# A change to a kernel

A Trainium2 kernel in raw Bass. Each change is traced through the code before it is run; then its result is given, and at the end why.

## The inputs

From the reference program:

~~~python
kernel_name = 'mk_flamingo_gated_d1_seqx_r8_e6acc1'
~~~

The reference program's inputs, by name, type and shape:

~~~text
x: float32 [16, 56, 128]
ctx_1024: float32 [16, 1500, 128]
mask_BxS2_bf1: bool [16, 1500]
g_xattn: float32 [1]
g_ffn: float32 [1]
L0_xattn_ln1_s: float32 [128]
L0_xattn_ln1_b: float32 [128]
L0_xattn_lnc_s: float32 [128]
L0_xattn_lnc_b: float32 [128]
L0_xattn_Wq: float32 [128, 1024]
L0_xattn_Wkv: float32 [128, 2048]
L0_xattn_null_kv: float32 [2, 64]
L0_xattn_Wo: float32 [1024, 128]
L0_xattn_lno_s: float32 [128]
L0_xattn_lno_b: float32 [128]
L0_ffn_wr: float32 [128, 8]
L0_ffn_br: float32 [8]
L0_ffn_w1: float32 [8, 128, 512]
L0_ffn_b1: float32 [8, 512]
L0_ffn_w2: float32 [8, 512, 128]
L0_ffn_b2: float32 [8, 128]
~~~

## The kernel

This version passes the check below. Parts that the changes do not touch are left out, as marked.

~~~python
import concourse.bass as bass
from concourse import mybir
from contextlib import ExitStack
def gated_cross_attention_moe_kernel(nc, x, ctx, mask, cols, rows, Wq, Wkv, Wo, wr, w1, b1, w2, b2,
                                     ident_f32, ident_f16, out):
    fp32, fp16 = mybir.dt.float32, mybir.dt.float16
    ALU = mybir.AluOpType
    ACT = mybir.ActivationFunctionType
    AX = mybir.AxisListType.X
    B, NQ, D = x.shape
    NKEY = ctx.shape[1]
    INNER = Wq.shape[1]
    H = 16
    DH = INNER // H
    NP = H // 2
    E, _, F = w1.shape
    FC = F // 128
    NC = 12
    CK = NKEY // NC
    R = H * NQ
    HR = R // 2
    RT = R // 128
    KB = NKEY // 3
    NMX = 3 * RT
    TT = 2 * NQ
    NT = B // 2
# ... lines 27 to 30 left out
    HC = NC // 2
# ... lines 32 to 43 left out
    with es:
        def sb(name, shape, dt=fp32):
            return es.enter_context(nc.sbuf_tensor(name, shape, dt))
        def sem(name):
            return es.enter_context(nc.semaphore(name))
        raw = sb("raw", [CK, 2, NC, D])
# ... lines 50 to 52 left out
        zTh = sb("zTh", [D, 2, NKEY], fp16)
        zTl = sb("zTl", [D, 2, NKEY], fp16)
        qh = sb("qh", [D, 2, R], fp16)
# ... lines 56 to 63 left out
        Af = sb("Af", [D, R])
# ... lines 65 to 68 left out
        M = sb("M", [D, H, D])
        st = sb("st", [CK, NC, 6])
# ... lines 71 to 81 left out
        t7 = sb("t7", [128, RT])
        P07 = sb("P07", [128, 2, RT])
# ... lines 84 to 86 left out
        idf = sb("idf", [128, 128])
# ... lines 88 to 96 left out
        nvrep = sb("nvrep", [128, TT])
        NVb = sb("NVb", [TT, D])
        early = sb("early", [128, 3 * INNER])
        Wq_s = early[:, 0:INNER]
        Wkv_s = early[:, INNER:3 * INNER]
# ... lines 102 to 105 left out
        Wo_s = sb("Wo_s", [128, NP, D])
        WqT = sb("WqT", [128, NP, D])
        WkT = sb("WkT", [128, NP, D])
        WvT = sb("WvT", [128, NP, D])
        x_s = sb("x_s", [TT, NT, D])
        y_s = sb("y_s", [TT, NT, D])
        xn = sb("xn", [TT, NT, D])
# ... lines 113 to 121 left out
        b1_s = sb("b1_s", [E * FC, 128])
        b1T = sb("b1T", [128, E * FC])
# ... lines 124 to 130 left out
        onehs = sb("onehs", [TT, NT, E])
        onehT = sb("onehT", [E, NT, TT])
        wst = sb("wst", [D, 2, 2, F])
        wh = sb("wh", [128, E, 2, F], fp16)
        wl = sb("wl", [128, E, 2, F], fp16)
        moe = sb("moe", [TT, NT, D])
        b2s = sb("b2s", [TT, GT, D])
        S = es.enter_context(nc.psum_tensor("S", [128, 4, 512], fp32))
        A = es.enter_context(nc.psum_tensor("A", [128, 2, 512], fp32))
        X = es.enter_context(nc.psum_tensor("X", [128, 2, 512], fp32))
        Xh = X[:, :, :].bitcast(fp16)
# ... lines 142 to 148 stand in the diff
        ld_idh = sem("ld_idh")
        ld_m = sem("ld_m")
        mask_ready = sem("mask_ready")
        ld_ctx = [sem("ld_ctx_even"), sem("ld_ctx_odd")]
# ... lines 153 to 165 left out
        wt_ready = sem("wt_ready")
        wt_copied = sem("wt_copied")
# ... lines 168 to 171 left out
        glo_done = sem("glo_done")
        m_ready = sem("m_ready")
        m_copied = sem("m_copied")
        c0_small = sem("c0_small")
        z0_done = sem("z0_done")
        nv_ready = sem("nv_ready")
        x8_stats = sem("x8_stats")
        x8_small = sem("x8_small")
        xt_in = sem("xt_in")
        xt_ready = sem("xt_ready")
        xt_copied = sem("xt_copied")
# ... lines 183 to 186 left out
        pv_done = sem("pv_done")
        a_copied = sem("a_copied")
        zt_ready = sem("zt_ready")
        zth_copied = sem("zth_copied")
        ztl_copied = sem("ztl_copied")
# ... lines 192 to 199 left out
        t7_done = sem("t7_done")
        p0_done = sem("p0_done")
        mt_ready = sem("mt_ready")
        slot_done = sem("slot_done")
        stats_done = sem("stats_done")
        zc_done = sem("zc_done")
        mb_done = sem("mb_done")
        split1_done = sem("split1_done")
        split2_done = sem("split2_done")
        r_done = sem("r_done")
        an_done = sem("an_done")
# ... lines 211 to 214 left out
        b1_ready = sem("b1_ready")
        b1_copied = sem("b1_copied")
# ... lines 217 to 241 left out
        def waiter(eng, gate):
            def wait_ge(s, value):
                eng.wait_ge(s, value)
                if not isinstance(value, int):
                    eng.sem_inc(gate, 1)
# ... lines 247 to 253 stand in the diff
            return dict(main=b >= 0, prep=b + 1 < B, znext=b + 2 < B, load=b + 3 < B,
                        tail=b >= 1, b_ge2=b >= 2, y=b >= 2 and b % 2 == 0, t0y=b >= 3 and b % 2 == 1,
                        prev=b >= 0, wexp=EXPERTS_SPLIT.get(b, ()), wload=EXPERTS_LOADED.get(b, ()),
                        group=b == B - 1)
        STEADY = [flags(4), flags(5)]
        for f_ in STEADY:
            f_["load"] = True
        def iterate(eng, body, last):
            for b in (-1, 0, 1):
                body(b, b % 2, flags(b))
            with eng.Fori(2, last - 1, 2) as i:
                body(i, 0, STEADY[0])
                body(i + 1, 1, STEADY[1])
            for b in range(last, B):
                body(b, b % 2, flags(b))
        block = es.enter_context(nc.Block())
        @block.sync
        def _(sp):
# ... lines 272 to 280 stand in the diff
            for dst, src in ((wr_s[:, :], wr), (b1_s[:, :], b1.rearrange("e (f p) -> (e f) p", p=128)), (b2_s[:, :], b2)):
                sp.dma_start(dst, src).then_inc(ld_f, 16)
            def load_expert(e):
                if e >= 2:
                    sp.wait_ge(wsplit, e - 1)
                sp.dma_start(wst[:, e % 2, 0, :], w1[e]).then_inc(ld_we[e % 2], 16)
                sp.dma_start(wst[:, e % 2, 1, :].rearrange("p (f d) -> p f d", d=D),
# ... lines 288 to 290 left out
            wait_ge = waiter(sp, sp_gate)
            def move_null(n):
                wait_ge(null_done, 2 * n + 2)
                sp.dma_start(null7[:, :], nullrow[0:1, :].rearrange("o (r t) -> o r t", t=RT)).then_inc(null_in, 16)
            def body(b, p, f):
                if f["load"]:
                    wait_ge(zc_done, b + 2)
                    wait_ge(stats_done, b + 2)
                    sp.dma_start(raw[:, 1 - p], ctx_v[b + 3]).then_inc(ld_ctx[1 - p], 16)
                if f["tail"]:
                    wait_ge(a_copied, b)
                    if f["b_ge2"]:
                        wait_ge(r_done, b - 1)
                    sp.dma_start(S7[:, :], Af[0:1, :].rearrange("o (r t) -> o r t", t=RT)).then_inc(s7_in, 16)
                if f["tail"]:
                    wait_ge(r_done, b)
                    sp.dma_start(r_dram[0, :].rearrange("(r t) -> r t", t=RT), R7[:, :]).then_inc(r_out, 16)
                    wait_ge(r_out, 16 * b)
                    if f["b_ge2"]:
                        wait_ge(an_done, b - 1)
                    sp.dma_start(Rb[:, :], r_dram[0:1, :].partition_broadcast(128)).then_inc(rb_in, 16)
                if f["znext"]:
                    wait_ge(t7_done, b + 2)
                    move_null(b + 2)
                for e in f["wload"]:
                    load_expert(e)
# ... lines 317 to 319 left out
            sp.wait_ge(a_copied, b)
            sp.wait_ge(r_done, b - 1)
            sp.dma_start(S7[:, :], Af[0:1, :].rearrange("o (r t) -> o r t", t=RT)).then_inc(s7_in, 16)
            sp.wait_ge(r_done, b)
            sp.dma_start(r_dram[0, :].rearrange("(r t) -> r t", t=RT), R7[:, :]).then_inc(r_out, 16)
            sp.wait_ge(r_out, 16 * b)
            sp.wait_ge(an_done, b - 1)
            sp.dma_start(Rb[:, :], r_dram[0:1, :].partition_broadcast(128)).then_inc(rb_in, 16)
            for g in range(NG):
                sp.wait_ge(fin_done, g + 1)
                sp.dma_start(out_v[:, g * GT:(g + 1) * GT, :], xn[:, g * GT:(g + 1) * GT, :]).then_inc(out_done, 16)
            sp.wait_ge(out_done, 16 * NG)
        @block.gpsimd
        def _(pool):
            wait_ge = waiter(pool, pool_gate)
            ch = Chain(pool_step, wait_ge)
            def ln_small(s, m, r, t1, t2, eps, done=None):
# ... lines 337 to 346 left out
                ins.then_inc(done, 1) if done else ch.link(ins)
# ... lines 348 to 351 left out
            def centre(p):
                ins = pool.tensor_tensor(zf[:, :, :], raw[:, p], wide(mu[:, :]), ALU.subtract)
                ins.then_inc(zc_done, 1)
# ... lines 355 to 357 left out
            def split(n, p, c0, done):
# ... lines 359 to 363 left out
                pool.tensor_tensor(lo, z, hi, ALU.subtract).then_inc(done, 1)
# ... lines 365 to 383 left out
            pool.wait_ge(stats_done, 1)
# ... lines 385 to 391 left out
            def body(b, p, f):
                if f["prep"] and f["main"]:
                    if f["tail"]:
                        wait_ge(pv_done, NC * b)
                        wait_ge(e_done, NC * b)
                    rows = mbias[:, b + 1, :] if isinstance(b, int) else \
                        mbias[:, :, :].rearrange("p b c -> p (b c)")[:, bass.ds((b + 1) * NC, NC)]
                    pool.tensor_copy(mb[:, 1 - p, :], rows).then_inc(mb_done, 1)
                    split(b + 1, 1 - p, HC, split2_done)
                if f["znext"]:
                    wait_ge(stats_done, b + 3)
                    znorm()
                    wait_ge(split2_done, b + 2)
                    centre(p)
                    wait_ge(zc_done, b + 3)
                    scale()
                    if f["main"]:
                        wait_ge(pv_done, NC * b + HC)
                    split(b + 2, p, 0, split1_done)
                if f["group"]:
                    ln_tiles(2, 1e-6, GT)
                    ln_tiles(3, 1e-5, GT)
                if f["tail"]:
                    wait_ge(rb_in, 16 * b)
                    if f["b_ge2"] and p == 1:
                        wait_ge(y_ready, b - 1)
                    pool.tensor_tensor(An[:, :, 1 - p, :], Af[:, :].rearrange("d (h n) -> d h n", n=NQ),
                                       Rb[:, :].rearrange("d (h n) -> d h n", n=NQ), ALU.mult).then_inc(an_done, 1)
                for e in f["wexp"]:
                    split_expert(e)
# ... lines 422 to 437 left out
            pool.tensor_tensor(An[:, :, 1, :], Af[:, :].rearrange("d (h n) -> d h n", n=NQ),
                               Rb[:, :].rearrange("d (h n) -> d h n", n=NQ), ALU.mult).then_inc(an_done, 1)
# ... lines 440 to 442 left out
        def _(act):
            act.dma_start(cols_s[:, :], cols).then_inc(ld_cols, 16)
            act.dma_start(idf[:, :], ident_f32).then_inc(ld_idf, 16)
            act.dma_start(idh[:, :], ident_f16).then_inc(ld_idh, 16)
            for s in range(6):
                dst = (WqT, WkT, WvT)[s // 2]
                act.wait_ge(wt_ready, s + 1)
                act.activation(dst[:, 4 * (s % 2):4 * (s % 2) + 4, :].rearrange("p t d -> p (t d)"),
                               X[:, s % 2, :], ACT.Copy, scale=ATT_SCALE * W_SCALE if s < 2 else 1.0).then_inc(wt_copied, 1)
            for s in range(4):
                h0 = 8 * (s // 2) + s % 2
                act.wait_ge(g_ready, s + 1)
                act.activation(Gh[:, h0:h0 + 7:2, :], S[:, s, :].rearrange("p (t d) -> p t d", d=D),
                               ACT.Copy).then_inc(ghi_done, 1)
            def xt_copy(i, scale, bias):
                act.wait_ge(xt_ready, i + 1)
                act.activation(xT[:, (i % 2) * GTOK:(i % 2 + 1) * GTOK], (A[:, i] if i < 2 else X[:, 1])[:, 0:GTOK],
                               ACT.Identity, scale=scale, bias=bias).then_inc(xt_copied, 1)
# ... lines 461 to 463 left out
            def exps(b, c, p, between=None):
                k = c % PB
                s = S[0:CK, 2 * (c % 2):2 * (c % 2) + 2, 0:HR]
                act.wait_ge(sim_done, NC * b + c + 1)
                if not (isinstance(b, int) and NC * b + c < PB):
                    act.wait_ge(pv_done, NC * b + c + 1 - PB)
                if c == 0:
                    act.wait_ge(mb_done, b + 1)
                act.activation(s, s, ACT.Exp, bias=mb[:, p, c:c + 1]).then_inc(e_done, 1)
                if between:
# ... lines 474 to 479 stand in the diff
                act.wait_ge(zt_ready, 4 * nb + j + 1)
                act.activation(dst[:, p, c0:c0 + HC * CK].rearrange("p (c k) -> p c k", k=CK),
                               XT[j % 2][:, :, 0:CK], ACT.Copy).then_inc(done, 1)
            def queries(n, p, j, n_ge1):
                act.wait_ge(q_ready, 2 * n + j + 1)
                act.activation(qh[:, p, j * HR:(j + 1) * HR], X[:, j, 0:HR], ACT.Identity,
                               scale=rowmask[:, 0:1], bias=rowbias[:, 0:1]).then_inc(qhi_done, 1)
                if n_ge1 and j == 0:
# ... lines 488 to 513 stand in the diff
                                       .rearrange("o (t r) -> o r t", t=RT), ACT.Copy).then_inc(slot_done, 1)
                        act.wait_ge(t7_done, nb + 1)
# ... lines 516 to 535 stand in the diff
                body(i + 1, 1, STEADY[1])
            body(B - 2, 0, flags(B - 2))
            body(B - 1, 1, flags(B - 1))
            def hidden(g):
                n, f = divmod(g, FC)
                s = S[:, g % 4, 0:GTOK]
                act.wait_ge(h_ready, g + 1)
                act.activation(s, s, ACT.Gelu, scale=1.0 / W_SCALE,
                               bias=b1T[:, FC * (n % E) + f:FC * (n % E) + f + 1]).then_inc(gf_done, 1)
# ... lines 545 to 547 left out
                act.activation(gh[:, n % 2, f, :], s, ACT.Copy).then_inc(gh_done, 1)
            def one_hot_copy(g):
                act.wait_ge(ohT_ready, g + 1)
                act.activation(onehT[:, g * GT:(g + 1) * GT, :].rearrange("e t n -> e (t n)"), X[0:E, 1, 0:GTOK],
                               ACT.Copy).then_inc(ohT_copied, 1)
            def bias2_copy(g):
                act.wait_ge(b2_ready, g + 1)
                if g:
# ... lines 556 to 566 stand in the diff
                if g == 39:
                    one_hot_copy(1)
                if g == 46:
                    bias2_copy(1)
                hidden(g)
        @block.vector
        def _(dve):
            ch = Chain(dve_step, dve.wait_ge)
            def stats(dst, src, n, done):
                for c in range(n):
                    ins = dve.bn_stats(dst[:, c, :], src[:, c, :])
                ins.then_inc(done, 1)
# ... lines 579 to 582 left out
            def apply_norm(i, dst, src, n, done):
                dve.wait_ge(x8_small, i + 1)
                ch.link(dve.tensor_tensor(dst, src, wide8(mu8[:, 0:n], n), ALU.subtract))
                ins = dve.tensor_tensor(dst, dst, wide8(rs8[:, 0:n], n), ALU.mult)
                ch.link(ins) if done is None else ins.then_inc(done, 1)
            def build_t():
# ... lines 589 to 594 left out
                dve.tensor_copy(nvrep[:, :], nv_c.broadcast_to([128, TT])).then_inc(t_ready, 1)
            def mask_columns():
                dve.wait_ge(ld_m, 16)
                ch.link(dve.tensor_copy(maskf[:, :, :], mask_s[:, :, :]))
                ch.link(dve.tensor_scalar(mbias[:, :, :], maskf[:, :, :], 1.0, MASK_BIAS, ALU.subtract, ALU.mult))
                dve.tensor_scalar(mcol[:, :, :], maskf[:, :, :], 1.0 - MASKED, MASKED, ALU.mult,
                                  ALU.add).then_inc(mask_ready, 1)
            def g_low(s):
                h0 = 8 * (s // 2) + s % 2
                dve.wait_ge(ghi_done, s + 1)
                dve.tensor_tensor(Gl[:, h0:h0 + 7:2, :], S[:, s, :].rearrange("p (t d) -> p t d", d=D),
                                  Gh[:, h0:h0 + 7:2, :], ALU.subtract).then_inc(glo_done, 1)
            def halves_hi(i):
                cs = slice((i % 2) * GTOK, (i % 2 + 1) * GTOK)
                dve.wait_ge(xt_copied, i + 1)
# ... lines 610 to 612 left out
                dve.tensor_tensor(xTl[:, cs], xT[:, cs], xTh[:, cs], ALU.subtract).then_inc(xhl_done, 1)
            dve.wait_ge(ld_x, 16)
            stats(st8, x_s, NT, x8_stats)
            build_t()
            dve.wait_ge(ld_ctx[0], 16)
# ... lines 618 to 642 stand in the diff
                if step == 0:
                    dve.wait_ge(x8_small, 2 * g + 3)
                    ch.link(dve.tensor_tensor(y, y, wide8(mu8[:, 0:GT], GT), ALU.subtract))
                if step == 1:
                    ch.link(dve.tensor_tensor(y, y, wide8(rs8[:, 0:GT], GT), ALU.mult))
# ... lines 648 to 656 left out
            def tokens(g, step):
# ... lines 658 to 661 left out
                else:
                    dve.tensor_tensor(xn[:, ts, :], xn[:, ts, :], wide8(rs8[:, 0:GT], GT), ALU.mult).then_inc(xt_in, 1)
            def route(g, step):
# ... lines 665 to 667 left out
                if step == 0:
                    dve.wait_ge(sc_ready, g + 1)
                    dve.tensor_tensor(scg, X[0:TT, 1, 0:GT * E].rearrange("p (t e) -> p t e", e=E),
                                      br_r.unsqueeze(1).broadcast_to([TT, GT, E]), ALU.add).then_inc(sc_copied, 1)
# ... lines 672 to 685 left out
            def reciprocals(b):
                dve.wait_ge(s7_in, 16 * (b + 1))
                dve.wait_ge(p0_done, b + 1)
# ... lines 689 to 692 left out
            def take_y(b, bank):
                dve.wait_ge(y_ready, b)
                dst = y_s[:, :, :].rearrange("p t d -> p (t d)")
                lo_ = (b - 2) * (D // 2)
                v = dst[:, lo_:lo_ + D] if isinstance(b, int) else dst[:, bass.ds(lo_, D)]
                dve.tensor_tensor(v, X[0:TT, bank, 0:D], NVb[:, :], ALU.add).then_inc(y_done, 2)
            def queries(n, p, j):
                dve.wait_ge(null_done, 2 * n + j + 1)
                dve.scalar_tensor_tensor(ql[:, p, j * HR:(j + 1) * HR], X[:, j, 0:HR], rowmask[:, 0:1],
# ... lines 702 to 711 stand in the diff
                dve.reduce_max(mx3[:, t, blk:blk + 1], X[:, j % 2, 0:KB], AX).then_inc(mx_red, 1)
            def body(b, p, f):
                nb, np_ = b + 1, 1 - p
                for c in range(NC):
                    j0 = 3 * (c - 2)
                    maxima = f["prep"] and 2 <= c <= 8
                    if maxima and c == 3:
                        dve.wait_ge(null_in, 16 * (nb + 1))
                        dve.tensor_scalar(null7s[:, :], null7[:, :], SHIFT - 1.0, None, ALU.add).then_inc(ns_done, 1)
                    if maxima:
                        reduce(nb, j0)
                        reduce(nb, j0 + 1)
                    if maxima and c == 8:
                        reduce(nb, j0 + 2)
                    if c == 9 and f["prep"]:
                        dve.wait_ge(mx_red, NMX * (nb + 1))
                        dve.wait_ge(ns_done, nb + 1)
# ... lines 729 to 731 left out
                        dve.wait_ge(mneg_done, nb + 1)
                        if f["prev"]:
                            dve.wait_ge(p0_done, nb)
                        dve.scalar_tensor_tensor(t7[:, :], mneg[:, :], 1.0, null7[:, :], ALU.add,
# ... lines 736 to 757 stand in the diff
                            stats(st8, y_s[:, 0:GT, :], GT, x8_stats)
# ... lines 759 to 771 stand in the diff
                        b_par[0] = 1 - p
                        reciprocals(b - 1)
                    if c == NC - 1 and f["y"]:
                        take_y(b, 0)
            queries(0, 0, 0)
            queries(0, 0, 1)
            for b in (-1, 0, 1):
                body(b, b % 2, flags(b))
            n0, PER = ch.n, 1 + 1
            with dve.Fori(2, B - 5, 2) as i:
# ... lines 782 to 801 left out
            def low(g):
                n, f = divmod(g, FC)
                dve.wait_ge(gh_done, g + 1)
                dve.tensor_tensor(gl[n % 2][:, f, :], S[:, g % 4, 0:GTOK], gh[:, n % 2, f, :],
                                  ALU.subtract).then_inc(gl_done, 1)
            def finish(g):
                ts = slice(g * GT, (g + 1) * GT)
                dve.wait_ge(ye_done, GT * E * (g + 1))
                dve.wait_ge(b2_copied, g + 1)
                dve.tensor_tensor(moe[:, ts, :], moe[:, ts, :], b2s[:, :, :], ALU.add).then_inc(moe_fin, 1)
                dve.wait_ge(moe_fin, g + 1)
# ... lines 813 to 822 stand in the diff
                    take_y(B, 1)
                    dve.wait_ge(y_done, B)
                    stats(st8, y_s[:, GT:NT, :], GT, x8_stats)
                if 0 <= g - Y_DVE - 3 < 6:
                    residual(1, g - Y_DVE - 3)
                if 0 <= g - Y_DVE - 11 < 2:
                    tokens(1, g - Y_DVE - 11)
                if g == Y_DVE + 15:
                    halves_hi(3)
                if g == Y_DVE + 16:
# ... lines 833 to 837 left out
            for t in range(GT):
                gather(NG * E - 1, t)
            finish(1)
        @block.tensor
        def _(pe):
            mm = pe.matmul
            pe.wait_ge(ld_idf, 16)
            pe.wait_ge(ld_wq, 16)
            for s in range(6):
                if s >= 2:
# ... lines 848 to 854 stand in the diff
                    if s < 2:
                        ins = pe.transpose(o, Wq_s[:, t * 128:(t + 1) * 128], idf[:, :])
                    else:
                        w0 = (s // 2 - 1) * INNER + t * 128
                        ins = mm(o, Wkv_s[:, w0:w0 + 128], T[:, :], start=True, stop=True)
                ins.then_inc(wt_ready, 1)
            pe.wait_ge(fold_k, 1)
            def head_product(s, i, lhs, rhs, bank):
                h = 8 * (s // 2) + s % 2 + 2 * i
                r0 = DH * (h % 2)
                return mm(bank[:, i * D:(i + 1) * D], lhs[r0:r0 + DH, h // 2, :], rhs[r0:r0 + DH, h // 2, :],
                          start=True, stop=True)
            for s in range(4):
                for i in range(4):
                    ins = head_product(s, i, WqT, WkT, S[:, s, :])
                ins.then_inc(g_ready, 1)
            def transpose_tokens(i, t0, bank):
                pe.wait_ge(xt_in, i + 1)
                for t in range(GT):
                    ins = pe.transpose(bank[:, t * TT:(t + 1) * TT], xn[:, t0 + t, :], idf[0:TT, 0:TT])
                ins.then_inc(xt_ready, 1)
            transpose_tokens(0, 0, A[:, 0])
            transpose_tokens(0, GT, A[:, 1])
            def value_step(k):
# ... lines 879 to 899 stand in the diff
                    pe.wait_ge(qlo_done, 2 * b + 2)
                    pe.wait_ge(zth_copied, 2 * b + 2)
                    pe.wait_ge(ztl_copied, 2 * b + 2)
                if not (isinstance(b, int) and NC * b + c < 2):
                    pe.wait_ge(lo_done, NC * b + c - 1)
                ks = slice(c * CK, (c + 1) * CK)
                for n, (z, q) in enumerate(((zTh, qh), (zTh, ql), (zTl, qh))):
                    for a in range(2):
                        ins = mm(S[0:CK, 2 * (c % 2) + a, 0:HR], z[:, p, ks], q[:, p, a * HR:(a + 1) * HR],
# ... lines 909 to 916 stand in the diff
                for z, q, a in ((zh, Ph, 0), (zh, Ph, 1), (zl, Ph, 0), (zl, Ph, 1), (zh, Pl, 0), (zh, Pl, 1)):
                    if n // 3 == half:
                        if n == 4:
                            pe.wait_ge(lo_done, NC * b + c + 1)
                        ins = mm(A[:, a, 0:HR], z[:, p, c, :], q[:, k, a * HR:(a + 1) * HR],
                                 start=(c == 0 and n < 2), stop=(c == NC - 1 and n >= 4))
                    n += 1
                if half == 1:
                    ins.then_inc(pv_done, 1)
            def zt(nb, p, j):
# ... lines 927 to 929 left out
                ins.then_inc(zt_ready, 1)
            def queries(n, p, j, n_ge1):
                if n_ge1 and j == 0:
                    pe.wait_ge(slot_done, n)
# ... lines 934 to 942 left out
            def aux(b, p, c, part, f):
                nb, np_ = b + 1, 1 - p
                if c == 0 and part < 2 and f["main"]:
                    pe.wait_ge(qlo_done, 2 * nb + 1 + part)
                    if part == 0:
                        if f["t0y"]:
                            pe.wait_ge(y_done, b - 1)
                        pe.wait_ge(split1_done, nb + 1)
                    zt(nb, np_, part)
                if c == 1 and part < 2 and f["main"]:
                    if part == 0:
                        pe.wait_ge(split2_done, nb + 1)
                    pe.wait_ge((zth_copied, ztl_copied)[part], 2 * nb + 1)
                    zt(nb, np_, 2 + part)
                if 2 <= c <= 8:
                    j = 3 * (c - 2) + part
                    blk, t = divmod(j, RT)
                    if j < 2:
                        pe.wait_ge((zth_copied, ztl_copied)[j], 2 * nb + 2)
                        if not f["main"]:
                            pe.wait_ge(qlo_done, 2)
                    else:
# ... lines 965 to 981 stand in the diff
                pe.wait_ge(an_done, b)
                for h in range(H):
                    ins = mm(X[0:TT, bank, 0:D], An[:, h, :, :].rearrange("d u n -> d (u n)"), M[:, h, :],
                             start=(h == 0), stop=(h == H - 1))
                ins.then_inc(y_ready, 2)
            def body(b, p, f):
                for c in range(NC):
                    scores = f["main"] if c + 2 < NC else f["prep"]
                    if c == 10 and f["main"]:
                        pv(b, c, p, f["tail"], 0)
                        pv(b, c, p, f["tail"], 1)
                    if scores:
                        sim(*ahead(b, c), p if c + 2 < NC else 1 - p)
                    for part in range(3):
                        if f["prep"]:
                            aux(b, p, c, part, f)
# ... lines 998 to 1014 stand in the diff
                        else:
                            pe.wait_ge(slot_done, b + 2)
                        project(b, 0)
            def route(g):
                pe.wait_ge(xt_copied, g + 3)
                for t in range(GT):
                    tile = g * GT + t
                    ins = mm(X[0:TT, 1, t * E:(t + 1) * E], xT[:, tile * TT:(tile + 1) * TT], wr_s[:, :], start=True, stop=True)
                ins.then_inc(sc_ready, 1)
            def one_hot(g):
                pe.wait_ge(oneh_done, g + 1)
                for t in range(GT):
                    ins = pe.transpose(X[0:E, 1, t * TT:(t + 1) * TT], oneh[:, g * GT + t, :], idf[0:TT, 0:TT])
                ins.then_inc(ohT_ready, 1)
# ... lines 1029 to 1033 left out
            def up(g):
                n, f = divmod(g, FC)
                e = n % E
                if g < 4:
                    pe.wait_ge(lo_done, NC * B - 1 + g // 2)
                else:
                    pe.wait_ge(gl_done, g - 3)
                if f == 0:
                    pe.wait_ge(wsplit, e + 1)
                    pe.wait_ge(xhl_done, 3 + n // E)
# ... lines 1044 to 1049 left out
            def down(n, t):
                k, e, p = GT * n + t, n % E, n % 2
                if k == 0:
                    pe.wait_ge(a_copied, B)
# ... lines 1054 to 1056 left out
                for f in range(FC):
                    if t == 0:
                        pe.wait_ge(gl_done, FC * n + f + 1)
                    for gg, w in ((gh[:, p], wh), (gh[:, p], wl), (gl[p], wh)):
                        ins = mm(YB[k % 3], gg[:, f, t * TT:(t + 1) * TT], w[:, e, 1, f * D:(f + 1) * D],
                                 start=(i == 0), stop=(i == 3 * FC - 1))
                        i += 1
                ins.then_inc(ye_ready, 1)
            pe.wait_ge(ld_idh, 16)
            pe.wait_ge(split1_done, 1)
            zt(0, 0, 0)
            zt(0, 0, 1)
            pe.wait_ge(split2_done, 1)
            pe.wait_ge(zth_copied, 1)
            zt(0, 0, 2)
            pe.wait_ge(ztl_copied, 1)
            zt(0, 0, 3)
            pe.wait_ge(fold_v, 1)
            pe.wait_ge(ld_wo, 16)
            for k in range(4):
                value_step(k)
            pe.wait_ge(xhl_done, 2)
            pe.wait_ge(glo_done, 4)
            pe.wait_ge(zth_copied, 2)
            queries(0, 0, 0, False)
            pe.wait_ge(ztl_copied, 2)
            queries(0, 0, 1, False)
            iterate(pe, body, B - 2)
# ... lines 1085 to 1100 stand in the diff
                    route(1)
                if k == 33:
                    one_hot(1)
                if k == 40:
                    bias2(1)
_INS = ['Wq', 'Wkv', 'Wo', 'wr', 'w1', 'b1', 'w2', 'b2']
# ... lines 1107 to 1133 left out
~~~

## The check

Each version is built for the chip and then run in the instruction-level simulator with its race detector on. The run must end, and the outputs must be finite and agree with the reference within bounds. A version can fail by a data race, a semaphore race, a deadlock, NaN or inf, wrong values, a read of memory that it has not written, or a refusal by the build. The simulator fills memory that was never written with NaN and refuses most reads of bytes that still belong to an earlier tile.

## Change 1, to the kernel above

~~~diff
--- before.py
+++ after.py
@@ -142,7 +142,8 @@
         XT = [Xh[:, i, 0:HC * TP].rearrange("p (c k) -> p c k", k=TP) for i in range(2)]
         ld_x = sem("ld_x")
         ld_wq = sem("ld_wq")
-        ld_wkv = sem("ld_wkv")
+        ld_wk = sem("ld_wk")
+        ld_wv = sem("ld_wv")
         ld_wo = sem("ld_wo")
         ld_cols = sem("ld_cols")
         ld_idf = sem("ld_idf")
@@ -247,7 +248,7 @@
             return wait_ge
         def ahead(b, c):
             return (b, c + 2) if c + 2 < NC else (b + 1, c + 2 - NC)
-        Y_PE, Y_DVE, XT_ACT = 8, 12, 26
+        Y_PE, Y_DVE, XT_ACT = 5, 10, 25
         EXPERTS_SPLIT = {0: (0, 1), 1: (2, 3), B - 2: (4, 5), B - 1: (6, 7)}
         EXPERTS_LOADED = {0: (2, 3), 1: (4, 5), B - 2: (6, 7)}
         def flags(b):
@@ -272,9 +273,10 @@
             sp.dma_start(x_s[:, :, :], x_v).then_inc(ld_x, 16)
             sp.dma_start(Wq_s, Wq).then_inc(ld_wq, 16)
             sp.dma_start(raw[:, 0], ctx_v[0]).then_inc(ld_ctx[0], 16)
-            sp.dma_start(Wkv_s, Wkv).then_inc(ld_wkv, 16)
+            sp.dma_start(Wkv_s[:, 0:INNER], Wkv[:, 0:INNER]).then_inc(ld_wk, 16)
             with nc.allow_non_contiguous_dma("the mask's 12-byte runs"):
                 sp.dma_start(mask_s[:, :, :], mask.rearrange("b (p c) -> p b c", c=NC)).then_inc(ld_m, 16)
+            sp.dma_start(Wkv_s[:, INNER:2 * INNER], Wkv[:, INNER:2 * INNER]).then_inc(ld_wv, 16)
             sp.dma_start(raw[:, 1], ctx_v[1]).then_inc(ld_ctx[1], 16)
             sp.dma_start(Wo_s[:, :, :], Wo.rearrange("(t p) n -> p t n", p=128)).then_inc(ld_wo, 16)
             sp.dma_start(rows_s[:, :], rows.partition_broadcast(TT)).then_inc(ld_f, 16)
@@ -474,6 +476,11 @@
                     between()
                 act.wait_ge(e_done, NC * b + c + 1)
                 act.activation(Ph[:, k, :].rearrange("p (a r) -> p a r", a=2), s, ACT.Copy).then_inc(hi_done, 1)
+            def value_copy(k):
+                h0 = 8 * (k // 2) + k % 2
+                act.wait_ge(m_ready, k + 1)
+                act.activation(M[:, h0:h0 + 7:2, :], A[:, k % 2, :].rearrange("p (t d) -> p t d", d=D),
+                               ACT.Copy).then_inc(m_copied, 1)
             def zt_copy(nb, p, j):
                 dst, done = ((zTh, zth_copied), (zTl, ztl_copied))[j % 2]
                 c0 = HC * CK * (j // 2)
@@ -488,26 +495,20 @@
                     act.wait_ge(null_in, 16 * n)
                 act.activation(nullrow[0:1, j * HR:(j + 1) * HR], X[0:1, j, 0:HR],
                                ACT.Copy, scale=-1.0 / W_SCALE).then_inc(null_done, 1)
-            def a_copy(b, b_ge1):
-                act.wait_ge(pv_done, NC * b + NC)
-                if b_ge1:
-                    act.wait_ge(an_done, b)
-                act.activation(Af[:, :].rearrange("d (a r) -> d a r", a=2), A[:, :, 0:HR], ACT.Copy).then_inc(a_copied, 1)
             def body(b, p, f):
                 nb, np_ = b + 1, 1 - p
                 for c in range(NC):
-                    if c == 0 and f["tail"]:
-                        a_copy(b - 1, f["b_ge2"])
                     if (f["main"] and c + 2 < NC) or (f["prep"] and c + 2 >= NC):
                         exps(*ahead(b, c), p if c + 2 < NC else np_,
+                             (lambda: shifts(nb, np_)) if c == 9 and f["main"] and f["prep"] else
                              (lambda j=c - 10: queries(b + 2, p, j, True)) if c >= 10 and f["znext"] else None)
-                    if f["group"] and c == 8:
+                    if f["group"] and c == 9:
                         xt_copy(2, 1.0, 0.0)
-                    if not f["prep"]:
-                        continue
-                    if c < 2 and f["main"]:
-                        zt_copy(nb, np_, 2 * c)
-                    if c == 9:
+                    if c == 9 and f["prep"] and not f["main"]:
+                        shifts(nb, np_)
+            def shifts(nb, np_):
+                if True:
+                    if True:
                         act.wait_ge(mt_ready, nb + 1)
                         act.activation(qh[0:1, np_, :].rearrange("o (r t) -> o r t", t=RT),
                                        X[0:1, :, :].rearrange("o a r -> o (a r)")[:, 0:R]
@@ -516,20 +517,19 @@
                         act.activation(P07[:, np_, :], t7[:, :], ACT.Exp).then_inc(p0_done, 1)
             for j in range(4):
                 zt_copy(0, 0, j)
+            value_copy(0)
             queries(0, 0, 0, False)
             queries(0, 0, 1, False)
-            for s in range(4):
-                h0 = 8 * (s // 2) + s % 2
-                act.wait_ge(m_ready, s + 1)
-                act.activation(M[:, h0:h0 + 7:2, :], S[:, s, :].rearrange("p (t d) -> p t d", d=D),
-                               ACT.Copy).then_inc(m_copied, 1)
-            act.wait_ge(nv_ready, 1)
-            act.activation(NVb[:, :], S[0:TT, 0, 0:D], ACT.Copy).then_inc(m_copied, 1)
-            act.wait_ge(b1_ready, 1)
-            act.activation(b1T[:, :], S[:, 1, 0:E * FC], ACT.Copy).then_inc(b1_copied, 1)
+            for k in range(1, 4):
+                value_copy(k)
             act.wait_ge(ld_f, 16 * 4)
             act.activation(gates, gates, ACT.Tanh).then_inc(tanh_done, 1)
-            for b in (-1, 0, 1):
+            body(-1, 1, flags(-1))
+            act.wait_ge(nv_ready, 1)
+            act.activation(NVb[:, :], A[0:TT, 0, 0:D], ACT.Copy).then_inc(m_copied, 1)
+            act.wait_ge(b1_ready, 1)
+            act.activation(b1T[:, :], A[:, 1, 0:E * FC], ACT.Copy).then_inc(b1_copied, 1)
+            for b in (0, 1):
                 body(b, b % 2, flags(b))
             with act.Fori(2, B - 3, 2) as i:
                 body(i, 0, STEADY[0])
@@ -556,11 +556,9 @@
                     act.wait_ge(moe_fin, g)
                 act.activation(b2s[:, :, :].rearrange("p t d -> p (t d)"), X[0:TT, 1, :], ACT.Copy).then_inc(b2_copied, 1)
             for g in range(NG * E * FC):
-                if g == 2:
-                    a_copy(B - 1, True)
-                if g == 4:
+                if g == 6:
                     one_hot_copy(0)
-                if g == 6:
+                if g == 8:
                     bias2_copy(0)
                 if g == XT_ACT:
                     xt_copy(3, 1.0, 0.0)
@@ -618,25 +616,25 @@
             stats(st, raw[:, 0], NC, stats_done)
             apply_norm(0, xn[:, :, :], x_s[:, :, :], NT, None)
             stats(st8, xn, NT, x8_stats)
+            mask_columns()
             dve.wait_ge(wt_copied, 4)
             dve.tensor_scalar(WkT[:, :, 0], WkT[:, :, 0], -1.0, nk_c, ALU.mult, ALU.add).then_inc(fold_k, 1)
-            mask_columns()
             dve.wait_ge(c0_small, 1)
             dve.tensor_tensor(zf[:, :, :], raw[:, 0], wide12(mu[:, :]), ALU.subtract).then_inc(zc_done, 1)
             dve.wait_ge(zc_done, 1)
             dve.tensor_tensor(zf[:, :, :], zf[:, :, :], wide12(rs[:, :]), ALU.mult).then_inc(z0_done, 1)
+            apply_norm(1, xn[:, :, :], xn[:, :, :], NT, xt_in)
+            for i in range(2):
+                g_low(i)
             dve.wait_ge(wt_copied, 6)
             dve.tensor_scalar(WvT[:, :, 0], WvT[:, :, 0], nv_c, None, ALU.subtract).then_inc(fold_v, 1)
-            g_low(0)
-            apply_norm(1, xn[:, :, :], xn[:, :, :], NT, xt_in)
-            dve.wait_ge(ld_ctx[1], 16)
-            stats(st, raw[:, 1], NC, stats_done)
-            g_low(1)
-            g_low(2)
-            g_low(3)
             for i in range(2):
                 halves_hi(i)
                 halves_lo(i)
+            for i in range(2, 4):
+                g_low(i)
+            dve.wait_ge(ld_ctx[1], 16)
+            stats(st, raw[:, 1], NC, stats_done)
             def residual(g, step):
                 ts = slice(g * GT, (g + 1) * GT)
                 y = y_s[:, ts, :]
@@ -702,10 +700,24 @@
                                          qh[:, p, j * HR:(j + 1) * HR], ALU.mult,
                                          ALU.subtract).then_inc(qlo_done, 1)
             def zt_copy(nb, p, j):
-                c0 = HC * CK * j
-                dve.wait_ge(zt_ready, 4 * nb + 2 * j + 2)
-                dve.tensor_copy(zTl[:, p, c0:c0 + HC * CK].rearrange("p (c k) -> p c k", k=CK),
-                                XT[1][:, :, 0:CK]).then_inc(ztl_copied, 1)
+                dst, done = ((zTh, zth_copied), (zTl, ztl_copied))[j % 2]
+                c0 = HC * CK * (j // 2)
+                dve.wait_ge(zt_ready, 4 * nb + j + 1)
+                dve.tensor_copy(dst[:, p, c0:c0 + HC * CK].rearrange("p (c k) -> p c k", k=CK),
+                                XT[j % 2][:, :, 0:CK]).then_inc(done, 1)
+            def a_copy(b, b_ge1):
+                dve.wait_ge(pv_done, NC * b + NC)
+                if b_ge1:
+                    dve.wait_ge(an_done, b)
+                dve.tensor_copy(Af[:, :].rearrange("d (a r) -> d a r", a=2), A[:, :, 0:HR]).then_inc(a_copied, 1)
+            def context_stats(n, p, ks, ld_value):
+                if ks[0] == 0:
+                    dve.wait_ge(zc_done, n)
+                    dve.wait_ge(ld_ctx[p], ld_value)
+                for k in ks:
+                    ins = dve.bn_stats(st[:, k, :], raw[:, p, k, :])
+                if ks[-1] == NC - 1:
+                    ins.then_inc(stats_done, 1)
             def reduce(nb, j):
                 blk, t = divmod(j, RT)
                 dve.wait_ge(mx_ready, NMX * nb + j + 1)
@@ -736,22 +748,20 @@
                                                  ALU.subtract).then_inc(t7_done, 1)
                     if c >= 10 and f["znext"]:
                         queries(b + 2, p, c - 10)
+                    if c == 0 and f["tail"]:
+                        a_copy(b - 1, f["b_ge2"])
+                    if c == 9 and f["load"]:
+                        context_stats(b + 3, 1 - p, range(HC), 16 * ((b - p) // 2 + 2 + p) if isinstance(b, int)
+                                      else (b - p) * 8 + 32 + 16 * p)
                     if (f["main"] and c + 2 < NC) or (f["prep"] and c + 2 >= NC):
                         sub(*ahead(b, c))
                     if maxima and c < 8:
                         reduce(nb, j0 + 2)
                     if c < 2 and f["main"] and f["prep"]:
-                        zt_copy(nb, np_, c)
-                    if c == 9 and f["load"]:
-                        dve.wait_ge(zc_done, b + 3)
-                        dve.wait_ge(ld_ctx[1 - p], 16 * ((b - p) // 2 + 2 + p) if isinstance(b, int)
-                                    else (b - p) * 8 + 32 + 16 * p)
-                        for k in range(HC):
-                            dve.bn_stats(st[:, k, :], raw[:, 1 - p, k, :])
-                    if c == 10 and f["load"]:
-                        for k in range(HC, NC):
-                            ins = dve.bn_stats(st[:, k, :], raw[:, 1 - p, k, :])
-                        ins.then_inc(stats_done, 1)
+                        zt_copy(nb, np_, 2 * c)
+                        if f["znext"]:
+                            context_stats(b + 2, p, range(HC + 3 * c, HC + 3 * c + 3), None)
+                        zt_copy(nb, np_, 2 * c + 1)
                     if f["group"]:
                         if c == 0:
                             dve.wait_ge(y_done, NT)
@@ -759,13 +769,13 @@
                         if 2 <= c <= 4:
                             residual(0, 2 * (c - 2))
                             residual(0, 2 * (c - 2) + 1)
-                        if c == 6:
+                        if c == 7:
                             tokens(0, 0)
                             tokens(0, 1)
-                        if c == 8:
+                        if c == 9:
                             halves_hi(2)
                             halves_lo(2)
-                        if c == 10:
+                        if c == 11:
                             route(0, 0)
                             route(0, 1)
                     if c == 5 and f["tail"]:
@@ -813,10 +823,12 @@
                 dve.scalar_tensor_tensor(xn[:, ts, :], moe[:, ts, :], gates[:, 1:2], x_s[:, ts, :], ALU.mult,
                                          ALU.add).then_inc(fin_done, 1)
             for g in range(NG * E * FC):
+                if g == 2:
+                    a_copy(B - 1, True)
                 low(g)
                 if g >= FC:
                     gather((g - FC) // GT, g % GT)
-                if g == 1:
+                if g == 4:
                     b_par[0] = 1
                     reciprocals(B - 1)
                 if g == Y_DVE:
@@ -848,7 +860,9 @@
                     pe.wait_ge(wt_copied, s - 1)
                 if s == 2:
                     pe.wait_ge(t_ready, 1)
-                    pe.wait_ge(ld_wkv, 16)
+                    pe.wait_ge(ld_wk, 16)
+                if s == 4:
+                    pe.wait_ge(ld_wv, 16)
                 for i in range(4):
                     t = 4 * (s % 2) + i
                     o = X[:, s % 2, i * D:(i + 1) * D]
@@ -879,21 +893,21 @@
                 if k < 16:
                     s, i = divmod(k, 4)
                     if i == 0:
-                        pe.wait_ge(glo_done, s + 1)
-                    ins = head_product(s, i, WvT, Wo_s, S[:, s, :])
+                        pe.wait_ge(*((xt_copied, s + 1) if s < 2 else (m_copied, s - 1)))
+                    ins = head_product(s, i, WvT, Wo_s, A[:, s % 2, :])
                     if i == 3:
                         ins.then_inc(m_ready, 1)
                 elif k < 16 + NP:
                     t = k - 16
                     if t == 0:
-                        pe.wait_ge(m_copied, 1)
-                    ins = mm(S[0:TT, 0, 0:D], nvrep[:, :], Wo_s[:, t, :], start=(t == 0), stop=(t == NP - 1))
+                        pe.wait_ge(m_copied, 3)
+                    ins = mm(A[0:TT, 0, 0:D], nvrep[:, :], Wo_s[:, t, :], start=(t == 0), stop=(t == NP - 1))
                     if t == NP - 1:
                         ins.then_inc(nv_ready, 1)
                 else:
                     pe.wait_ge(ld_f, 16 * 4)
-                    pe.wait_ge(m_copied, 2)
-                    pe.transpose(S[:, 1, 0:E * FC], b1_s[:, :], idf[0:E * FC, 0:E * FC]).then_inc(b1_ready, 1)
+                    pe.wait_ge(m_copied, 4)
+                    pe.transpose(A[:, 1, 0:E * FC], b1_s[:, :], idf[0:E * FC, 0:E * FC]).then_inc(b1_ready, 1)
             def sim(b, c, p):
                 if c == 0:
                     pe.wait_ge(slot_done, b + 1)
@@ -909,8 +923,12 @@
                                  start=(n == 0), stop=(n == 2))
                 ins.then_inc(sim_done, 1)
             def pv(b, c, p, b_ge1, half):
-                if c == 0 and half == 0 and b_ge1:
-                    pe.wait_ge(a_copied, b)
+                if c == 0 and half == 0:
+                    if b_ge1:
+                        pe.wait_ge(a_copied, b)
+                    else:
+                        pe.wait_ge(m_copied, 5)
+                        pe.wait_ge(b1_copied, 1)
                 k, n = c % PB, 0
                 if half == 0:
                     pe.wait_ge(hi_done, NC * b + c + 1)
@@ -965,17 +983,20 @@
                         pe.wait_ge(mx_red, NMX * nb + j - 1)
                     mm(X[:, j % 2, 0:KB], qh[:, np_, t:R:RT], zTh[:, np_, blk * KB:(blk + 1) * KB],
                        start=True, stop=True).then_inc(mx_ready, 1)
-                    if not f["main"]:
-                        value_step(4 + j)
-                if c == 9 and part == 0 and not f["main"]:
-                    pe.wait_ge(m_copied, 5)
-                    pe.wait_ge(b1_copied, 1)
+                    if not f["main"] and j % 2:
+                        value_step(4 + j // 2)
+                if c == 9 and not f["main"] and part == 1:
+                    value_step(14)
+                    value_step(15)
                 if c == 9 and part == 2:
                     pe.wait_ge(mneg_done, nb + 1)
                     for t in range(RT):
                         ins = mm(X[0:1, t // 4, (t % 4) * 128:(t % 4 + 1) * 128], mneg[:, t:t + 1], idh[:, :],
                                  start=True, stop=True)
                     ins.then_inc(mt_ready, 1)
+                    if not f["main"]:
+                        for k in range(16, 17 + NP):
+                            value_step(k)
                 if c == 10 and part >= 1 and f["znext"]:
                     queries(b + 2, p, part - 1, True)
             def project(b, bank):
@@ -998,17 +1019,15 @@
                         if f["main"] and c != 10 and part < 2:
                             pv(b, c, p, f["tail"], part)
                     if f["group"]:
-                        if c == 7:
+                        if c == 8:
                             transpose_tokens(1, 0, X[:, 1])
-                        if c == 9:
+                        if c == 10:
                             route(0)
-                        if c == 10:
                             up(0)
                             up(1)
                         if c == NC - 1:
                             up(2)
                             up(3)
-                            one_hot(0)
                     if c == NC - 1 and f["y"]:
                         if f["znext"]:
                             pe.wait_ge(qlo_done, 2 * b + 5)
@@ -1085,16 +1104,17 @@
             LEAD = FC + 1
             for g in range(4, LEAD):
                 up(g)
+            one_hot(0)
             for k in range(NG * E * GT):
                 if k + LEAD < NG * E * FC:
                     up(k + LEAD)
                 down(k // GT, k % GT)
-                if k == 0:
+                if k == 2:
                     bias2(0)
                 if k == Y_PE:
                     pe.wait_ge(b2_copied, 1)
                     project(B, 1)
-                if k == Y_DVE + 9:
+                if k == Y_DVE + 10:
                     pe.wait_ge(y_done, B)
                     transpose_tokens(2, GT, X[:, 1])
                 if k == 28:
~~~

### Trace

1. The hunks in order.
 - `ld_wkv` becomes `ld_wk` and `ld_wv`.
 - `Y_PE, Y_DVE, XT_ACT` go from 8, 12, 26 to 5, 10, 25.
 - The `Wkv` DMA is cut into two column halves, with the mask DMA between them.
 - ACT gains `value_copy` (A banks into M), loses `a_copy` and its steady `zt_copy`, and nests `shifts` inside `exps` at c=9. The `NVb` and `b1T` copies move after body(-1) and read A.
 - In ACT's expert loop, the one-hot copy moves to g=6 and the bias copy to g=8.
 - The DVE setup is reordered.
 - DVE takes both `zt_copy` kinds and `a_copy`. `context_stats` is split between body b (c=9) and body b+1 (c=0,1).
 - Some of the group steps shift by one c. DVE `a_copy(B-1)` runs at g=2 and `reciprocals(B-1)` at g=4.
 - PE: `value_step` uses A instead of S, the `m_copied`/`b1_copied` waits move to `pv`, and `one_hot(0)`, `bias2(0)`, `route(0)` and the last token transpose move.

2. Weight loads. PE waits `ld_wk` at s=2 and `ld_wv` at s=4. With `w0 = (s // 2 - 1) * INNER + t * 128`, s=2,3 read columns below INNER and s=4,5 the rest. Each semaphore has one DMA of 16. Closed.

3. DVE setup order: can it stall? `mask_columns` needs only `ld_m`. `fold_k` needs `wt_copied` 4, which PE s=0..3 supplies without `fold_k`. `apply_norm(1)` gives `xt_in`. `g_low(0)` and `g_low(1)` need `ghi_done`, which follows `fold_k`. `halves_hi` needs `xt_copied`, whose inputs have been issued by then. `fold_v` precedes PE's wait on it and needs only `wt_copied` 6. The second `stats(st, ...)` overwrites `st` after `c0_small`. Some aliases of `early` are left out, so an overlap with `maskf` cannot be tested.

4. Value steps in A. Step 0 waits `xt_copied` 1, so A0's token transpose has been read; step 4 waits `xt_copied` 2 for A1. Steps 8 and 12 wait `m_copied` 1 and 2, which are the copies of A0 and A1. In body(-1), j runs 0..20; odd j=1..19 gives steps 4..13, then 14 and 15 at c=9 part 1, then 16..24 at part 2. All are covered once, since `range(16, 17 + NP)` ends at the b1 step. Step 16 waits `m_copied` 3 (A0 read for k=2) and step 24 waits 4 (A1 read for k=3).

5. Does ACT order block this? ACT runs `value_copy(0)`, both queries, `value_copy(1..3)`, tanh, then body(-1). Step 12 (j=17) needs only `value_copy(1)`, fed by step 7. `value_copy(3)` needs step 15, before `mt_ready`; ACT does not have to reach `shifts` for it. `mneg_done` needs DVE and `null_in`, and the null row comes from queries that ACT has already run. `NVb` and `b1T` follow body(-1), whose exps(0,0) and (0,1) need sims at c=10 and 11, not pv. PE's first `pv(0,0)` waits `m_copied` 5 and `b1_copied` 1. This closes both the cycle and the overwrite of A.

6. S after the move. The first sim overwrites banks that `g_low` reads. PE's `pe.wait_ge(glo_done, 4)` before `queries` covers that, so dropping the old c=9 wait is harmless for S. Reading `NVb` in `take_y` is ordered by `m_copied` 5, PE's pv and `y_ready`.

7. `context_stats`. In body(-1), p=1, `context_stats(2, 0, range(6), 32)` waits `zc_done` 2 and `ld_ctx[0]` 32; SP's load needs `zc_done` 1 and `stats_done` 1. Body 0 runs chunks 6..8 and 9..11 on raw[:,0], then raises `stats_done` to 3. The pool's body 0 waits 3. Does DVE need that pool step first? Its `zt_copy(1, 1, 0)` needs `split1_done` 2, made in the pool's body(-1), and `split2_done` 2 comes ahead of the stats wait in pool body 0. No cycle.

 In a middle body b=6, p=0, c=9 waits `zc_done` 9, made after the pool's `stats_done` 9 from c=1 of that same body. At the end, load at b requires b+3<B and the completion in body b+1 requires (b+1)+2<B, the same condition. SP's reload of raw[:,1-p] waits `stats_done` b+2, the completion for that buffer's old context. Reuse of `st` is guarded by `zc_done` b+3, after `znorm`.

8. `a_copy` on DVE. In body b it waits `pv_done` 12b. `pv(b-1,11)` needs `sub(b-1,11)`, done at DVE c=9 of body b-1. It also waits `an_done` b-1, from the pool's body b-1, whose `rb_in` depends on `reciprocals` at c=5 there. PE's `pv(b,0)` waits `a_copied` b before writing A. The Trainium skill's PSUM page makes any two engines in one bank and quadrant a collision; here the semaphores separate PE from DVE, and ACT no longer reads A.

9. `shifts` inside exps(b,11). It waits `mt_ready` and `t7_done` before emitting hi for chunk 11. PE at c=9 reaches `mneg` with pv(b,9) only, needing hi of chunk 9. DVE makes `t7` before the `sub(b,11)` that needs that hi. PE asks for hi 11 only at c=11. Closed. The lambda is called at once, so its captured variables do not change.

10. zt copies. Both `zth_copied` and `ztl_copied` rise once per half-batch; ACT makes counts 1..2 and DVE the rest. DVE's are gated by `zt_ready` 5, after PE has waited for the earlier ones. X banks are reused after the matching copies: parts at c=1 wait 2·nb+1, maxima wait 2·nb+2.

11. Group body b=15. Tokens at DVE c=7 feed PE's transposes at c=8 into X1. ACT copies after exps(15,11) at c=9, and DVE `halves` follow `sub(15,11)` at c=9. PE `route(0)` at c=10 waits `xt_copied` 3, and `up(0)` waits `xhl_done` 3 and `lo_done` 191, all already reachable. DVE's route at c=11 reads X1. `one_hot(0)` waits `oneh_done`, after that read.

12. Expert tail, first trips. PE: `up(4)` (`gl_done` 1), `one_hot(0)`, then k=0 `up(5)` and `down(0,0)`, which waits `a_copied` 16. DVE gives this at g=2, before `low(2)`, needing only `pv_done` 192 and `an_done` 15. `down(0,0)` then needs `gl_done` 4, with lows 2 and 3 free to run. At g=4 DVE gathers k=0, then does reciprocals. ACT's g=6 one-hot copy needs `ohT_ready`, already issued. `bias2(0)` at k=2 follows `up(7)`, so the copy before `hidden(8)` is fed.

13. Middle trips. At k=5 PE waits `b2_copied` 1, then projects after `an_done` 16, fed by DVE g=4. `take_y` at g=10 follows gather of k=6, which PE issues after the projection. `transpose_tokens(2, ...)` at k=20: `down(5,0)` needs `gl_done` 24, while tokens at g=21 and 22 need gathers up to k=18 only. ACT stops before `hidden(25)` for `xt_ready` 4; PE's k=20 needs only `low(23)`. `halves_hi(3)` at g=25 follows. `up(32)` at k=27 needs `xhl_done` 4, from halves near g=26. No cycle.

14. Last tail place. `route(1)` stays at k=28, and `down(28)` needs `gl_done` 32. DVE's `route(1, ...)` lines are left out; were they tied to `Y_DVE` closely they could wait too early at g=30. Nothing printed shows that, and PE and ACT use absolute numbers there (33, 39, 40, 46).

15. Weighing. No fault was found in the printed lines. The riskiest new access is the value products in A, closed by `pe.wait_ge(m_copied, 5)` and `b1_copied` before `pv(0,0)`. Next is the split statistics, closed by `zc_done`. The remaining doubt is the hidden DVE route placement and the `early` aliases. The forecast is a pass.

Verdict before the run: it passes the check (chance of passing: 80 in 100).

### Result

The version failed with a data race.

~~~text
PsumBankConflict: PSUM bank conflict (core 0): PE WRITE(X) and the earlier Activation READ(X) both use PSUM bank 6, partitions 0-31, and nothing orders them: the earlier instruction is Activation instruction #8 and engine PE is only synchronized with Activation instructions through #7.
Prior Instruction I-830 : ACT Activation wait:S[wt_ready]>=5 out=[dt.float32@WvT_set:[[1024, 128], [1, 512]]] in=[dt.float32@X_set:[[1024, 128], [1, 512]], 0, 1, 0] func=ActivationFunctionType.Copy  update:S[wt_copied]++1
Current Instruction I-3364 :  PE Matmult wait:S[split1_done]>=1 out=[dt.float16@X_set:[[2048, 128], [1, 125]]] in=[dt.float16@idh_set:[[128, 125], [1, 125]], dt.float16@zh_set:[[3072, 125], [1, 128]]] start_tensor_calc=True stop_tensor_calc=True is_transpose=True tile_size=(128, 128) tile_position=(0, 0) 
~~~

## Trying a fix

The message pairs PE's write of X (I-3364, waiting `split1_done` 1: `zt(0, 0, 0)`) with Activation #8, the X read that waits `wt_ready` 5. That is ACT's s=4 copy of bank 0 into `WvT`; after three DMAs, s=0 is #4. PE's last wait on these copies, at s=5, asks for `wt_copied` 4, so it knows ACT through #7. Formerly DVE ran `fold_v`'s wait for `wt_copied` 6 before `apply_norm(1, ...)`, so PE's wait on `xt_in` in `transpose_tokens` implied all six copies. The change moved `apply_norm(1, ...)` ahead of that wait. `zt(0, 0, 1)` has the same gap against the s=5 copy. PE must therefore wait for `wt_copied` 6 before the first `zt`; a direct wait there keeps the new DVE order.

~~~diff
--- before.py
+++ after.py
@@ -1083,4 +1083,5 @@
                 ins.then_inc(ye_ready, 1)
             pe.wait_ge(ld_idh, 16)
+            pe.wait_ge(wt_copied, 6)
             pe.wait_ge(split1_done, 1)
             zt(0, 0, 0)
~~~

ACT raises `wt_copied` exactly six times, in order, and each copy needs only PE work issued before this wait, so 6 is reachable and no later increment can race. The wait orders both X banks before `zt(0, 0, 0)` and `zt(0, 0, 1)`. The remaining risk is a second fault behind this one, chiefly in left-out lines such as DVE's `route(1, ...)` placement or buffers sharing `early`. The patch itself adds no cycle. Chance of passing: 85 in 100.

The patched version passed the check.

The run confirms the cause and the patch cures the fault; the patched version was not run on a chip. "PE must therefore wait for `wt_copied` 6 before the first `zt`" asks too much: 5 is enough for `zt(0, 0, 0)`, and 6 is needed only by `zt(0, 0, 1)`. The patch also orders the first after ACT's s=5 copy, which the first does not need. Moving `pe.wait_ge(fold_v, 1)` above both would also order them.

## Why change 1 failed

The deciding rule comes from the message and the Trainium skill's PSUM page: accesses by two engines to one bank and quadrant must be ordered. Before the change, `xt_in` carried that order, and so did `g_low(0)` ahead of it, since `ghi_done` follows all six copies on ACT's FIFO queue. By that page an overlap on a chip raises `PSUM_COLLISION` and mostly gives the reader wrong data, so harm is possible there.

The trace in hindsight. Step 3 missed the fault. It asked of the reordered DVE setup "can it stall?", looked for overwrites only in `st` and `early`, and said, rightly but without bearing on X, that `fold_v` "precedes PE's wait on it and needs only `wt_copied` 6". It never asked which order the moved `xt_in` had been carrying to PE. Listing PE's waits ahead of the first `zt` would have exposed the gap, since `pe.wait_ge(fold_v, 1)` stands below the four `zt` calls.

Step 10 then closed X with "X banks are reused after the matching copies", having checked only the steady parts at c=1 and the maxima. It skipped the first `zt`, whose earlier reader is the weight copy and not a `zt_copy`.

Step 15 named the value products in A as the riskiest new access; the conflict is in X. The patched version passed, so the check found no second fault behind this one, and step 14's doubt about the left-out route lines did not come true in it.

Step 8's "ACT no longer reads A" is false of the setup: `value_copy` and the copies into `NVb` and `b1T` read A on ACT. It holds only from `pv(0,0)` on, which waits for those copies, and the failure did not turn on it.

To carry over. When a step that raises a semaphore is moved above a wait on its engine, list what later waiters got through that wait, and recheck every access that relied on it, in SBUF and in PSUM by bank and quadrant, against the earlier accesses by other engines.
